# A change to a kernel

A Trainium2 kernel in raw Bass. Each change is traced through the code before it is run; then its result is given, and at the end why.

## The inputs

From the reference program:

~~~python
kernel_name = 'mk_gnn_ffn_d4_gnn_r32_f2af26'
~~~

The reference program's inputs, by name, type and shape:

~~~text
x: float32 [625, 256]
src: int32 [10000]
dst: int32 [10000]
edge_attr_128: float32 [10000, 128]
edge_attr_18: float32 [10000, 18]
edge_attr_256: float32 [10000, 256]
edge_attr_54: float32 [10000, 54]
L0_gnn_w_f1a: float32 [54, 64]
L0_gnn_w_f1b: float32 [64, 256]
L0_gnn_w_f2a: float32 [18, 64]
L0_gnn_w_f2b: float32 [64, 256]
L0_gnn_c1_wl: float32 [256, 256]
L0_gnn_c1_bl: float32 [256]
L0_gnn_c1_wr: float32 [256, 256]
L0_gnn_c2_wl: float32 [256, 256]
L0_gnn_c2_bl: float32 [256]
L0_gnn_c2_wr: float32 [256, 256]
L0_gnn_lin1_w: float32 [256, 256]
L0_gnn_lin1_b: float32 [256]
L0_gnn_lin2_w: float32 [256, 256]
L0_gnn_lin2_b: float32 [256]
L0_gnn_cat_w: float32 [512, 256]
L0_gnn_cat_b: float32 [256]
L0_gnn_gn_w: float32 [256]
L0_gnn_gn_b: float32 [256]
L0_gnn_gn_ms: float32 [256]
L0_ffn_Wr: float32 [256, 8]
L0_ffn_br: float32 [8]
L0_ffn_W1: float32 [8, 256, 512]
L0_ffn_b1: float32 [8, 512]
L0_ffn_W2: float32 [8, 512, 256]
L0_ffn_b2: float32 [8, 256]
L0_ffn_gamma: float32 [256]
L0_ffn_beta: float32 [256]
L1_gnn_Wn: float32 [256, 256]
L1_gnn_bn: float32 [256]
L1_gnn_We: float32 [256, 128]
L1_gnn_be: float32 [256]
L1_gnn_attn: float32 [1, 1, 256]
L1_ffn_Wr: float32 [256, 8]
L1_ffn_br: float32 [8]
L1_ffn_W1: float32 [8, 256, 256]
L1_ffn_b1: float32 [8, 256]
L1_ffn_g1: float32 [8, 256]
L1_ffn_be1: float32 [8, 256]
L1_ffn_m1: float32 [8, 256]
L1_ffn_v1: float32 [8, 256]
L1_ffn_W2: float32 [8, 256, 256]
L1_ffn_b2: float32 [8, 256]
L1_ffn_g2: float32 [8, 256]
L1_ffn_be2: float32 [8, 256]
L1_ffn_m2: float32 [8, 256]
L1_ffn_v2: float32 [8, 256]
L1_ffn_Wo: float32 [8, 256, 256]
L1_ffn_bo: float32 [8, 256]
L2_gnn_W1: float32 [256, 128]
L2_gnn_b1: float32 [128]
L2_gnn_g1: float32 [128]
L2_gnn_be1: float32 [128]
L2_gnn_W2: float32 [128, 64]
L2_gnn_b2: float32 [64]
L2_gnn_g2: float32 [64]
L2_gnn_be2: float32 [64]
L2_gnn_Wfc: float32 [448, 256]
L2_gnn_bfc: float32 [256]
L2_ffn_gate_w: float32 [256, 16]
L2_ffn_gate_b: float32 [16]
L2_ffn_w1: float32 [16, 256, 512]
L2_ffn_b1: float32 [16, 512]
L2_ffn_w2: float32 [16, 512, 256]
L2_ffn_b2: float32 [16, 256]
L2_ffn_gamma: float32 [256]
L2_ffn_beta: float32 [256]
L3_gnn_W_l: float32 [256, 256]
L3_gnn_b_l: float32 [256]
L3_gnn_W_r: float32 [256, 256]
L3_gnn_ln_gamma: float32 [256]
L3_gnn_ln_beta: float32 [256]
L3_ffn_W_fx: float32 [256, 512]
L3_ffn_b_fx: float32 [512]
L3_ffn_W_x: float32 [256, 512]
L3_ffn_b_x: float32 [512]
L3_ffn_W_slice: float32 [64, 64]
L3_ffn_b_slice: float32 [64]
L3_ffn_W_q: float32 [64, 64]
L3_ffn_W_k: float32 [64, 64]
L3_ffn_W_v: float32 [64, 64]
L3_ffn_W_out: float32 [512, 256]
L3_ffn_b_out: float32 [256]
L3_ffn_temperature: float32 [1, 8, 1, 1]
~~~

## The kernel

This version passes the check below. Parts that the changes do not touch are left out, as marked.

~~~python
from contextlib import ExitStack
import numpy as np
import concourse.bass as bass
from concourse import mybir
F32 = mybir.dt.float32
BF16 = mybir.dt.bfloat16
F16 = mybir.dt.float16
I32 = mybir.dt.int32
ALU = mybir.AluOpType
ACT = mybir.ActivationFunctionType
AX = mybir.AxisListType
N, C, E = 625, 256, 10000
P, KC = 128, C // 128
# ... lines 14 to 47 left out
    def do(self, ins, sem=None):
        self(ins, sem)
        self.settle()
class Memory:
    def __init__(self, nc, ctx):
        def sb(name, shape, dt=F32):
            return ctx.enter_context(nc.sbuf_tensor(name, shape, dt))
# ... lines 55 to 69 left out
        self.srci = sb("srci", [TP, ET], I32)
        self.dsti = sb("dsti", [TP, ET], I32)
# ... lines 72 to 81 left out
        self.end_rows = nc.dram_tensor("end_rows", (3, ET, TP), F16, kind="Internal").ap()
        self.words = sb("words", [1, NQ // 2], I32)
# ... lines 84 to 90 left out
class Stage:
# ... lines 92 to 103 left out
    def sb(self, name, shape, dt=F32):
        return self.ctx.enter_context(self.nc.sbuf_tensor(f"{self.name}_{name}", shape, dt))
    def credit(self, eng, *names):
        for name in names:
            eng.nop(nofuse=True).then_inc(self.sem(name), 1)
# ... lines 109 to 136 left out
def setup(nc, m, A):
    with ExitStack() as ctx:
        st = Stage(nc, ctx, "setup")
        ramp = st.sb("ramp", [P, 640], I32)
        pint = st.sb("pint", [P, 1], I32)
        block = ctx.enter_context(nc.Block())
        @block.sync
        def _(sp):
            sp.dma_start(m.x[:, :, :], A["x"].rearrange("(t p) c -> p t c", p=TP)).then_inc(st.sem("loads"), 16)
            sp.dma_start(m.cols[:, :], A["cols"]).then_inc(st.sem("loads"), 16)
            sp.dma_start(m.rows[:, :], A["rows"][None, :].to_broadcast([P, NROW])).then_inc(st.sem("loads"), 16)
# ... lines 148 to 169 left out
def l0_gnn(nc, m, A):
    names = ["c1_wl", "c1_wr", "c2_wl", "c2_wr", "lin1_w", "lin2_w"]
    with ExitStack() as ctx:
# ... lines 173 to 176 left out
        table = nc.dram_tensor("l0_nodes", (N, C), F32, kind="Internal").ap()
# ... lines 178 to 181 left out
        with ExitStack() as inner:
            sb = Stage(nc, inner, "l0e").sb
            idx = sb("idx", [TP, 8], I32)
# ... lines 185 to 194 left out
            def _(sp):
# ... lines 196 to 198 left out
                sp.dma_start(table.rearrange("(t p) c -> p t c", p=TP), m.xn[:, :, :]).then_inc(s("table"), 16)
                with sp.Fori(0, NQ // 2) as i:
                    for h in range(2):
                        sp.wait_ge(s(f"feat_used{h}"), i + 1)
                        sp.dma_start(feat[h][:, :], A["featT"][:, bass.ds(i * 1000 + h * 500, 500)])\
                            .then_inc(s(f"feat{h}"), 16)
                        sp.wait_ge(s(f"quad_used{h}"), i + 1)
                        sp.dma_start(gate[h][:, :, :], gate_d[bass.ds(i * 2 + h, 1)].rearrange("q p u c -> (q p) u c"))\
# ... lines 207 to 209 left out
            def _(pool):
                steps = Steps(pool, s("pool"))
                norm_pool(nc, m, pool, st, steps)
                pool.wait_ge(s("table"), 16)
                with pool.Fori(0, NQ // 2) as i:
                    for h in range(2):
                        pool.wait_ge(s(f"quad_used{h}"), i + 1)
                        pool.nop(nofuse=True)
                        nc.gpsimd.tensor_copy(idx[:, 4 * h:4 * h + 4], m.srci[:, bass.ds(i * 8 + 4 * h, 4)])\
                            .then_inc(s("idx"), 1)
                        pool.wait_ge(s("idx"), i * 2 + (h + 1))
                        pool.nop(nofuse=True)
                        for u in range(4):
                            pool.indirect_dma_start(
                                out=xg[h][:, u, :], out_offset=None, in_=table,
                                in_offset=bass.IndirectOffsetOnAxis(ap=idx[:, 4 * h + u:4 * h + u + 1], axis=0),
# ... lines 226 to 235 left out
            def _(dve):
# ... lines 237 to 239 left out
                with dve.Fori(0, NQ // 2) as i:
                    word = word_of(dve, m, i)
                    for h in range(2):
                        dve.wait_ge(s(f"msg_used{h}"), i + 1)
                        for t in range(NT):
                            with dve.If(has(word, h, t)):
                                nc.vector.tensor_tensor(oh[h][:, :, t * TP:(t + 1) * TP],
                                                        m.iota16[0:TP, t * TP:(t + 1) * TP].unsqueeze(1).to_broadcast([TP, 4, TP]),
                                                        m.dst16[:, bass.ds(i * 8 + 4 * h, 4)].unsqueeze(2).to_broadcast([TP, 4, TP]),
# ... lines 249 to 412 left out
def l0_ffn(nc, m, A):
    NE, F, FK = 8, 512, 4
    ROWLEN = 2052
    CAPACITY = float(int(np.ceil(N * 1.25 / NE)))
    with ExitStack() as ctx:
        st = Stage(nc, ctx, "l0f")
        s, sb = st.sem, st.sb
# ... lines 420 to 430 left out
        row_idx = sb("row_idx", [P, 2], I32)
# ... lines 432 to 441 left out
        def _(pool):
            steps = Steps(pool, s("pool"))
            norm_pool(nc, m, pool, st, steps)
            for j in range(2):
                pool.wait_ge(s("chosen"), j + 1)
                pool.indirect_dma_start(out=expert[j][:, :], out_offset=None, in_=A["l0f_experts"],
                                        in_offset=bass.IndirectOffsetOnAxis(ap=row_idx[:, j:j + 1], axis=0))\
# ... lines 449 to 472 left out
        def _(dve):
# ... lines 474 to 476 left out
            steps.do(nc.vector.tensor_reduce(xsum[:, :], m.xnT[:, :, :], AX.X, ALU.add))
# ... lines 478 to 481 left out
            def softmax_top(n, logits):
                steps.do(nc.vector.tensor_reduce(c[:, 2:3], logits, AX.X, ALU.max))
# ... lines 484 to 498 left out
            for j in range(2):
                steps.do(nc.vector.tensor_reduce(c[:, 4 + j:5 + j], left, AX.X, ALU.max))
                steps.do(nc.vector.tensor_scalar(r[:, 10, :], left, c[:, 4 + j:5 + j], -1000.0, ALU.is_equal, ALU.mult))
                steps.do(nc.vector.tensor_tensor(r[:, 10, :], r[:, 10, :], m.iota[:, 0:NE], ALU.add))
                steps.do(nc.vector.tensor_reduce(c[:, 6 + j:7 + j], r[:, 10, :], AX.X, ALU.min))
# ... lines 504 to 578 left out
def word_of(eng, m, i):
    return eng.value_load(m.words[0:1, bass.ds(i, 1)], min_val=0, max_val=1023)
def has(word, h, t):
    return (word & (1 << (NT * h + t))) > 0
def edges(nc, m, A):
    with ExitStack() as ctx:
        st = Stage(nc, ctx, "edg")
        s, sb = st.sem, st.sb
# ... lines 587 to 607 left out
        def _(sp):
# ... lines 609 to 613 left out
            sp.dma_start(srow[:, :], m.end_rows[0].rearrange("t p -> (t p)")[None, :].to_broadcast([TP, E])).then_inc(s("srow"), 16)
            with sp.Fori(0, NQ // 2) as i:
                for h in range(2):
                    sp.wait_ge(s(f"ea_used{h}"), i + 1)
                    sp.dma_start(ea[h][:, :, :], ea_d[bass.ds(i * 2 + h, 1)].rearrange("q p u c -> (q p) u c"))\
                        .then_inc(s(f"ea{h}"), 16)
        @block.gpsimd
        def _(pool):
            st.credit(pool, "ea_used0", "ea_used1")
            pool.wait_ge(s("vrow"), 2)
            with pool.Fori(0, NQ // 2) as i:
                for h in range(2):
                    pool.wait_ge(s(f"ea{h}"), (i + 1) * 16)
                    pool.wait_ge(s(f"prod_used{h}"), i + 1)
                    nc.gpsimd.tensor_tensor(prod[h][:, :, :], ea[h][:, :, :],
                                            vrow[:, :].unsqueeze(1).to_broadcast([TP, 4, P]), ALU.mult)\
# ... lines 630 to 647 left out
        def _(dve):
# ... lines 649 to 652 left out
            for j, (n, ends) in enumerate((("src", m.src), ("dst", m.dst))):
# ... lines 654 to 657 left out
                steps.do(nc.vector.tensor_reduce(place[:, j, :], above[:, 1:NT, :].rearrange("p t e -> p e t"), AX.X, ALU.add))
                steps.do(nc.vector.scalar_tensor_tensor(place[:, j, :], place[:, j, :], -float(TP), ends[:, :], ALU.mult, ALU.add),
                         s("places"))
            steps(nc.vector.tensor_reduce(per_quad[:, :, :].rearrange("p q t -> p t q"),
                                          m.inside["dst"][:, :, :].rearrange("p t (q u) -> p t q u", u=4), AX.X, ALU.add), s("per_group"))
# ... lines 663 to 667 left out
            steps.do(nc.vector.tensor_tensor(bits[:, :, :], bits[:, :, :],
                                             power[:, :].unsqueeze(1).to_broadcast([1, NQ // 2, 2 * NT]), ALU.mult))
            with nc.allow_low_precision("sums of powers of two under 1024"):
                steps(nc.vector.tensor_reduce(m.words[:, :], bits[:, :, :], AX.X, ALU.add), s("tables"))
# ... lines 672 to 675 left out
            dve.wait_ge(s("tables"), 1)
            with dve.Fori(0, NQ // 2) as i:
                word = word_of(dve, m, i)
                for h in range(2):
                    dve.wait_ge(s(f"oh_used{h}"), i + 1)
                    for u in range(4):
                        nc.vector.tensor_scalar(ohs[h][:, u, :], m.iota16[0:TP, 0:N], m.src[:, bass.ds(i * 8 + (4 * h + u), 1)],
                                                None, ALU.is_equal).then_inc(s("ohs"), 1)
                    for t in range(NT):
                        with dve.If(has(word, h, t)):
                            nc.vector.tensor_tensor(ohd[h][:, :, t * TP:(t + 1) * TP],
                                                    m.iota16[0:TP, t * TP:(t + 1) * TP].unsqueeze(1).to_broadcast([TP, 4, TP]),
                                                    m.dst16[:, bass.ds(i * 8 + 4 * h, 4)].unsqueeze(2).to_broadcast([TP, 4, TP]),
                                                    ALU.is_equal)
                    dve.wait_ge(s(f"ea_used{h}"), i + 2)
                    nc.vector.tensor_reduce(m.score_e[:, bass.ds(i * 8 + 4 * h, 4)], prod[h][:, :, :], AX.X, ALU.add)\
# ... lines 692 to 695 left out
        def _(pe):
# ... lines 697 to 715 left out
            pe.wait_ge(s("tables"), 1)
# ... lines 717 to 741 left out
def l1_gnn(nc, m, A):
# ... lines 743 to 745 left out
    with ExitStack() as ctx:
        st = Stage(nc, ctx, "l1g")
        s, sb = st.sem, st.sb
        arow_d = nc.dram_tensor("l1_scores", (ET, TP), F32, kind="Internal").ap()
        table = nc.dram_tensor("l1_nodes", (N, C), F32, kind="Internal").ap()
# ... lines 751 to 763 left out
        idx = sb("idx", [TP, 8], I32)
# ... lines 765 to 779 left out
        def _(sp):
            sp.dma_start(wnT[:, :, :], A["wnT"].rearrange("p (k n) -> p k n", k=KC)).then_inc(s("w"), 16)
            row = lambda n: m.end_rows[n].rearrange("t p -> (t p)")[None, :].to_broadcast([TP, E])
            sp.wait_ge(s("hs"), NT)
            sp.dma_start(table.rearrange("(t p) c -> p t c", p=TP), hs[:, :, :]).then_inc(s("table"), 16)
# ... lines 785 to 790 left out
            with sp.Fori(0, E // (5 * CH)) as i:
                for h in range(5):
                    sp.wait_ge(s(f"max_done{h}"), i + 1)
                    sp.dma_start(arow[h],
                                 arow_d.rearrange("t p -> (t p)")[bass.ds(i * (5 * CH) + h * CH, CH)][None, :].to_broadcast([TP, CH]))\
                        .then_inc(s(f"arow{h}"), 16)
        @block.gpsimd
        def _(pool):
            steps = Steps(pool, s("pool"))
            norm_pool(nc, m, pool, st, steps)
            pool.wait_ge(s("table"), 16)
            with pool.Fori(0, NQ // 2) as i:
                for h in range(2):
                    pool.wait_ge(s(f"kept{h}"), i + 1)
                    pool.nop(nofuse=True)
                    nc.gpsimd.tensor_copy(idx[:, 4 * h:4 * h + 4], m.srci[:, bass.ds(i * 8 + 4 * h, 4)]).then_inc(s("idx"), 1)
                    pool.wait_ge(s("idx"), i * 2 + (h + 1))
                    pool.nop(nofuse=True)
                    for u in range(4):
                        pool.indirect_dma_start(
                            out=hg[h][:, u, :], out_offset=None, in_=table,
                            in_offset=bass.IndirectOffsetOnAxis(ap=idx[:, 4 * h + u:4 * h + u + 1], axis=0),
                        ).then_inc(s(f"hg{h}"), 16)
        @block.scalar
        def _(act):
# ... lines 816 to 822 left out
            def keep(first, last):
                with act.Fori(first, last) as i:
                    for h in range(2):
                        act.wait_ge(s(f"hg{h}"), (i + 1) * 64)
                        act.nop(nofuse=True)
                        nc.scalar.activation(G[:, bass.ds(i * 8 + 4 * h, 4), 0:C], hg[h][:, :, :], ACT.Copy)\
# ... lines 829 to 834 left out
        def _(dve):
# ... lines 836 to 847 left out
            def picked(n, bank, turn):
# ... lines 849 to 851 left out
                steps.do(nc.vector.tensor_tensor(sel[n].rearrange("p e (j t) -> p e j t", t=NT), values,
                                                 m.inside[n][:, :, :].rearrange("p t e -> p e t").unsqueeze(2).to_broadcast([TP, ET, 3, NT]),
                                                 ALU.mult))
                steps.do(nc.vector.tensor_reduce(got[:, :], sel[n], AX.X, ALU.add))
# ... lines 856 to 867 left out
            with dve.Fori(0, E // (5 * CH)) as i:
                for h in range(5):
                    word = word_of(dve, m, i * 5 + h)
                    dve.wait_ge(s(f"arow{h}"), (i + 1) * 16)
                    for t in range(NT):
                        edges_of_t = (word & ((1 << t) | (1 << (NT + t)))) > 0
                        with dve.If(edges_of_t) as branch:
                            nc.vector.tensor_scalar(off[:, :], drow[:, bass.ds(i * (5 * CH) + h * CH, CH)], dcol[:, t:t + 1],
                                                    -BIG, ALU.not_equal, ALU.mult).then_inc(s("off"), 1)
                            dve.wait_ge(s("off"), i * (10 * NT) + (2 * (h * NT + t) + 1))
                            dve.nop(nofuse=True)
# ... lines 879 to 881 left out
                            dve.nop(nofuse=True)
                        with dve.Else():
                            dve.nop(nofuse=True).then_inc(s("off"), 2)
# ... lines 885 to 890 left out
            with dve.Fori(0, NQ // 2) as i:
                word = word_of(dve, m, i)
                for h in range(2):
                    dve.wait_ge(s(f"woh_used{h}"), i + 1)
                    for t in range(NT):
                        with dve.If(has(word, h, t)):
                            for u in range(4):
                                nc.vector.tensor_scalar(woh[:, h, u, t * TP:(t + 1) * TP], m.iota[0:TP, t * TP:(t + 1) * TP],
                                                        m.dst[:, bass.ds(i * 8 + (4 * h + u), 1)],
                                                        w[:, bass.ds(i * 8 + (4 * h + u), 1)], ALU.is_equal, ALU.mult)
# ... lines 901 to 913 left out
        def _(pe):
# ... lines 915 to 947 left out
            with pe.Fori(0, NQ // 2) as i:
                word = word_of(pe, m, i)
                for h in range(2):
                    pe.wait_ge(s(f"kept{h}"), i + 2)
                    pe.wait_ge(s(f"woh{h}"), i + 1)
                    for t in range(NT):
                        with pe.If(has(word, h, t)):
                            for u in range(4):
                                nc.tensor.matmul(m.ps[0:TP, t, 0:C + 1], woh[:, h, u, t * TP:(t + 1) * TP],
                                                 G[:, bass.ds(i * 8 + (4 * h + u), 1), :].rearrange("p a c -> p (a c)"),
# ... lines 958 to 960 left out
class Experts:
    def __init__(self, hidden):
# ... lines 963 to 972 left out
        self.uses = [len(range(b, len(self.units), 8)) for b in range(8)]
        self.at = {u: k for k, u in enumerate(self.units)}
    def before(self, k, i):
        return i * self.uses[k % 8] + (k // 8 + 1)
    def left(self, k, i):
        return i * self.uses[k % 8] + (k // 8 + 2)
    def after(self, k, i):
        return i * self.uses[k % 8] + (k // 8 + 1)
# ... lines 981 to 984 left out
    def load(self, sp, s, i, bufs, source, again=True):
        for layer in range(len(self.hidden) + 1):
            for e in range(2):
                if again:
                    k = self.last_reader(layer, e)
                    sp.wait_ge(s(f"made{k % 8}"), self.after(k, i) - self.uses[k % 8])
                sp.dma_start(bufs[layer][e][:, :], source[bass.ds(i * 2 + e, 1), layer].rearrange("a p n -> (a p) n"))\
# ... lines 992 to 1016 left out
    def scalar(self, nc, m, act, s, i, hT, coef):
        for k, (layer, e, part, c) in enumerate(self.units):
            if layer < len(self.hidden):
# ... lines 1020 to 1022 left out
                act.nop(nofuse=True)
                nc.scalar.activation(hT[layer][e][:, c, a:b], m.ps[:, k % 8, 0:b - a], ACT.Relu, bias=bias, scale=scale)\
                    .then_inc(s(f"free{k % 8}"), 1)
    def vector(self, nc, m, dve, s, i, gate, acc):
        final = len(self.hidden)
        for k, (layer, e, t, _) in enumerate(self.units):
            if layer == final:
                dve.wait_ge(s(f"made{k % 8}"), self.after(k, i))
                j = self.at[(final, 1 - e, t, 0)]
                dve.wait_ge(s(f"free{j % 8}"), self.left(j, i) - (self.uses[j % 8] if e == 0 else 0))
                nc.vector.scalar_tensor_tensor(acc[:, t, :], m.ps[0:TP, k % 8, 0:C], gate[:, t, bass.ds(i * 2 + e, 1)],
# ... lines 1034 to 1060 left out
def l1_ffn(nc, m, A):
    NE = 8
    plan = Experts([2, 2])
    with ExitStack() as ctx:
        st = Stage(nc, ctx, "l1f")
        s, sb = st.sem, st.sb
# ... lines 1067 to 1099 left out
        def coef(layer, e, c):
            return coefs[:, 2 * layer, bass.ds(e * 2 + c, 1)], coefs[:, 2 * layer + 1, bass.ds(e * 2 + c, 1)]
# ... lines 1102 to 1111 left out
        def _(dve):
# ... lines 1113 to 1117 left out
            steps.do(nc.vector.tensor_reduce(top[:, :], score[:, :, :], AX.X, ALU.max))
            steps(nc.vector.tensor_tensor(score[:, :, :], score[:, :, :], top[:, :].unsqueeze(2).to_broadcast([TP, NT, NE]),
                                          ALU.subtract), s("exp_in"))
            dve.wait_ge(s("exp_out"), 1)
            steps.do(nc.vector.tensor_reduce(tot[:, :], gate[:, :, :], AX.X, ALU.add))
            steps.do(nc.vector.reciprocal(top[:, :], tot[:, :]))
            steps(nc.vector.tensor_tensor(gate[:, :, :], gate[:, :, :], top[:, :].unsqueeze(2).to_broadcast([TP, NT, NE]),
# ... lines 1125 to 1129 left out
            for b in range(8):
                dve.wait_ge(s(f"free{b}"), plan.uses[b] * (NE // 2) + 1)
# ... lines 1132 to 1146 left out
        s, sb = st.sem, st.sb
# ... lines 1148 to 1198 left out
            steps = Steps(dve, s("dve"))
            for t in range(NT):
                steps(nc.vector.tensor_copy(adj[:, t, :], m.count[:, t, :]))
            steps.settle()
            for t in range(NT):
                steps(nc.vector.tensor_tensor(adj[:, t, t * TP:(t + 1) * TP], adj[:, t, t * TP:(t + 1) * TP],
                                              m.ident[0:TP, 0:TP], ALU.add), s("adj"))
            norm_vector(nc, m, dve, st, steps)
            dve.wait_ge(s("dinv"), 1)
            for t in range(NT):
                steps(nc.vector.tensor_scalar(diag[:, t, :], m.ident[0:TP, 0:TP], dinv[:, t:t + 1], None, ALU.mult), s("diag"))
            dve.wait_ge(s("dinvT"), 2)
            dve.wait_ge(s("w"), 32)
            for n, d in enumerate(dims):
                bias, gam, bet = [m.col("L2_gnn_" + x)[:, 0:1] for x in ("b1", "g1", "be1")] if n == 0 else \
                    [b2[:, x:x + 1] for x in range(3)]
                for i, (a, b) in enumerate(HALF):
                    dve.wait_ge(s(f"o_made{n}"), i + 1)
                    steps.do(nc.vector.tensor_tensor(o[n][0:d, a:b], m.ps[0:d, 1 + i, 0:b - a], dinvT[0:d, a:b], ALU.mult))
                    steps.do(nc.vector.tensor_scalar(o[n][0:d, a:b], o[n][0:d, a:b], bias, None, ALU.add))
                for t in range(NT):
                    steps(nc.vector.bn_stats(bst[0:d, t, :], o[n][0:d, t * TP:(t + 1) * TP]))
                steps.settle()
                steps(nc.vector.bn_aggr(bmv[0:d, :], bst[0:d, :, :].rearrange("p t s -> p (t s)")), s("bn_var"))
                dve.wait_ge(s("bn_rstd"), n + 1)
                steps.do(nc.vector.tensor_tensor(bt[0:d, 2:3], bt[0:d, 1:2], gam, ALU.mult))
                steps.do(nc.vector.tensor_tensor(bt[0:d, 4:5], bmv[0:d, 0:1], bt[0:d, 2:3], ALU.mult))
                steps(nc.vector.tensor_tensor(bt[0:d, 3:4], bet, bt[0:d, 4:5], ALU.subtract), s("bn_coef"))
                if n == 0:
                    dve.wait_ge(s("xT"), 1)
            for t in range(NT):
                dve.wait_ge(s("fc_made"), t + 1)
                steps.do(nc.vector.tensor_scalar(res[:, t, :], m.ps[0:TP, 3 + t, 0:C], 0.0, None, ALU.max))
                steps(nc.vector.tensor_tensor(m.x[:, t, :], m.x[:, t, :], res[:, t, :], ALU.add))
            steps.settle()
        @block.tensor
        def _(pe):
            pe.wait_ge(s("adj"), NT)
            for d in range(NT):
                for t in range(NT):
                    ins = nc.tensor.matmul(m.ps[0:TP, 5, d:d + 1], adj[:, t, d * TP:(d + 1) * TP], m.ones[0:TP, 0:1],
                                           start=t == 0, stop=t == NT - 1)
            ins.then_inc(s("deg_made"), 1)
            norm_tensor(nc, m, pe, st)
            pe.wait_ge(s("xnT_done"), XNT)
            pe.wait_ge(s("w"), 32)
            pe.wait_ge(s("diag"), NT)
            for t in range(NT):
                b, c = (1, t * TP) if t < 4 else (2, 0)
                ins = nc.tensor.matmul(m.ps[:, b, c:c + TP], m.ones[0:TP, :], diag[:, t, :], start=True, stop=True)
                if t >= 3:
                    ins.then_inc(s("dinvT_made"), 1)
            for t in range(NT):
                for k in range(KC):
                    ins = nc.tensor.matmul(m.ps[0:TP, 3 + t, 0:D1], m.xnT[:, k, t * TP:(t + 1) * TP], w1[:, k, :],
                                           start=k == 0, stop=k == KC - 1)
                ins.then_inc(s("h_made0"), 1)
            for n, (d, h) in enumerate(((D1, h1), (D2, h2))):
                if n == 1:
                    pe.wait_ge(s("xT"), 1)
                    for t in range(NT):
                        nc.tensor.matmul(m.ps[0:TP, 3 + t, 0:D2], xT[0][:, t * TP:(t + 1) * TP], w2[:, :], start=True,
                                         stop=True).then_inc(s("h_made1"), 1)
                pe.wait_ge(s(f"h{n}"), NT)
                pe.wait_ge(s("dinvT"), 2)
                for i, (a, b) in enumerate(HALF):
                    for t in range(NT):
                        ins = nc.tensor.matmul(m.ps[0:d, 1 + i, 0:b - a], h[:, t, :], adj[:, t, a:b], start=t == 0,
                                               stop=t == NT - 1)
                    ins.then_inc(s(f"o_made{n}"), 1)
            pe.wait_ge(s("xT"), 2)
            for t in range(NT):
                cols = slice(t * TP, (t + 1) * TP)
                parts = [(m.xnT[:, 0, cols], wfc[:, 0, :]), (m.xnT[:, 1, cols], wfc[:, 1, :]), (xT[0][:, cols], wfc[:, 2, :]),
                         (xT[1][0:D2, cols], wfc[0:D2, 3, :]), (m.ones[0:1, 0:TP], m.row("L2_gnn_bfc", 1))]
                for j, (lhsT, rhs) in enumerate(parts):
                    ins = nc.tensor.matmul(m.ps[0:TP, 3 + t, 0:C], lhsT, rhs, start=j == 0, stop=j == 4)
                ins.then_inc(s("fc_made"), 1)
def l2_ffn(nc, m, A):
    NE, NB = 16, 26
# ... lines 1279 to 1285 stand in the diff
        w1 = [sb(f"w1{h}", [P, 1024]) for h in range(2)]
        w2 = [sb(f"w2{h}", [P, 1024]) for h in range(2)]
        empty = sb("empty", [P, C])
        xb = [sb(f"xb{h}", [P, C]) for h in range(2)]
        xT = [sb(f"xT{h}", [P, KC, P]) for h in range(2)]
        hT = [sb(f"hT{h}", [P, 4, P]) for h in range(2)]
        yb = [sb(f"yb{h}", [P, C]) for h in range(2)]
        yg = sb("yg", [TP, 2, NT, C])
        score = sb("score", [TP, NT, NE])
        left = sb("left", [TP, NT, NE])
        pick = sb("pick", [TP, 2, NT, NE])
        at = sb("at", [TP, 2, NT, NE])
        low = sb("low", [TP, NT, NE])
        top = sb("top", [TP, 8, NT])
        gate = sb("gate", [TP, NT, NE])
        gateT = sb("gateT", [NE, N])
        chosen = sb("chosen", [TP, NT, NE], BF16)
        lower = sb("lower", [TP, TP], BF16)
        all16 = sb("all16", [TP, TP], BF16)
        blocks = sb("blocks", [TP, NE])
        ends = [sb(f"ends{v}", [TP, NE]) for v in range(2)]
        first = sb("first", [TP, NE])
        slot = sb("slot", [TP, 2, NT])
        slot_i = sb("slot_i", [TP, 2, NT], I32)
        after = sb("after", [1, NB, NE])
        owner = sb("owner", [1, NB])
        table = sb("table", [1, 2, NB], I32)
        acc = sb("acc", [TP, NT, C])
        z = sb("z", [TP, NT, C])
        block = ctx.enter_context(nc.Block())
        def expert_of(eng, b):
            return eng.value_load(table[0:1, 0, bass.ds(b, 1)], min_val=0, max_val=NE - 1)
        def used(eng, b):
            return eng.value_load(table[0:1, 1, bass.ds(b, 1)], min_val=0, max_val=1) > 0
        @block.sync
        def _(sp):
# ... lines 1322 to 1328 stand in the diff
                for h in range(2):
                    e = expert_of(sp, i * 2 + h)
                    with sp.If(used(sp, i * 2 + h)):
                        for l, (w, last_use) in enumerate(((w1, "h_made1"), (w2, "y_made"))):
# ... lines 1333 to 1338 stand in the diff
            st.credit(pool, "yb_free0", "yb_free1")
            steps(nc.gpsimd.memset(empty[:, :], 0.0), s("empty"))
            norm_pool(nc, m, pool, st, steps)
            pool.wait_ge(s("cleared"), 16)
            pool.wait_ge(s("slots"), 1)
            for t in range(NT):
                for j in range(2):
                    pool.indirect_dma_start(out=xs_d, out_offset=bass.IndirectOffsetOnAxis(ap=slot_i[:, j, t:t + 1], axis=0),
# ... lines 1347 to 1366 stand in the diff
                                            in_offset=bass.IndirectOffsetOnAxis(ap=slot_i[:, j, t:t + 1], axis=0))\
                        .then_inc(s(f"yg{t}"), 16)
            pool.wait_ge(s("z_stats"), NT)
            steps.do(nc.gpsimd.tensor_scalar(m.veps[0:TP, :], m.mv[:, :, 1], 1e-5, None, ALU.add))
            steps(nc.gpsimd.tensor_tensor(m.rstd[0:TP, :], m.veps[0:TP, :], m.mhalf[0:TP, 0:NT], ALU.pow), s("z_rstd"))
        @block.scalar
        def _(act):
            st.credit(act, "hT0", "hT1")
            norm_scalar(nc, m, act, st)
            act.wait_ge(s("exp_in"), 1)
# ... lines 1377 to 1382 stand in the diff
                    with act.If(used(act, i * 2 + h)):
                        for c in range(4):
                            if c % 2 == 0:
                                act.wait_ge(s(f"h_made{c // 2}{h}"), i + 2)
# ... lines 1387 to 1392 stand in the diff
                return ap.unsqueeze(2).to_broadcast([TP, NT, NE])
            steps = Steps(dve, s("dve"))
            st.credit(dve, "y_taken0", "y_taken1")
            steps(nc.vector.memset(all16[:, :], 1.0))
            steps(nc.vector.tensor_scalar(lower[:, :], m.iota16[0:TP, 0:TP], m.pcol[0:TP, :], None, ALU.is_gt), s("lower"))
            norm_vector(nc, m, dve, st, steps)
            dve.wait_ge(s("scores"), NT)
            steps.do(nc.vector.tensor_copy(score[:, :, :], m.ps[0:TP, 3, 0:NT * NE].rearrange("p (t e) -> p t e", t=NT)))
            iota = m.iota[0:TP, 0:NE].unsqueeze(1).to_broadcast([TP, NT, NE])
            src = score
            for j in range(2):
                steps.do(nc.vector.tensor_reduce(top[:, j, :], src[:, :, :], AX.X, ALU.max))
                steps.do(nc.vector.tensor_tensor(low[:, :, :], src[:, :, :], wide(top[:, j, :]), ALU.is_equal))
                steps.do(nc.vector.tensor_scalar(low[:, :, :], low[:, :, :], -1000.0, None, ALU.mult))
                steps.do(nc.vector.tensor_tensor(low[:, :, :], low[:, :, :], iota, ALU.add))
                steps.do(nc.vector.tensor_reduce(top[:, 4 + j, :], low[:, :, :], AX.X, ALU.min))
                steps.do(nc.vector.tensor_tensor(pick[:, j, :, :], low[:, :, :], wide(top[:, 4 + j, :]), ALU.is_equal))
                if j == 0:
                    steps.do(nc.vector.tensor_scalar(low[:, :, :], pick[:, 0, :, :], -1e30, None, ALU.mult))
                    steps.do(nc.vector.tensor_tensor(left[:, :, :], score[:, :, :], low[:, :, :], ALU.add))
                    src = left
            steps(nc.vector.tensor_tensor(chosen[:, :, :], pick[:, 0, :, :], pick[:, 1, :, :], ALU.add), s("chosen"))
            steps(nc.vector.tensor_tensor(top[:, 2, :], top[:, 1, :], top[:, 0, :], ALU.subtract), s("exp_in"))
            dve.wait_ge(s("ranked"), 1)
            nodes = m.ps[0:TP, 7, 0:NE]
            steps.do(nc.vector.tensor_scalar(blocks[:, :], nodes, 0.5, None, ALU.is_ge))
            for k in range(1, NT):
                steps.do(nc.vector.scalar_tensor_tensor(blocks[:, :], nodes, k * P + 0.5, blocks[:, :], ALU.is_ge, ALU.add))
            src, d = blocks, 1
            while d < NE:
                dst = ends[1] if src is ends[0] else ends[0]
                steps(nc.vector.tensor_copy(dst[:, 0:d], src[:, 0:d]))
                steps.do(nc.vector.tensor_tensor(dst[:, d:NE], src[:, d:NE], src[:, 0:NE - d], ALU.add))
                src, d = dst, 2 * d
            end = src
            steps.do(nc.vector.tensor_tensor(first[:, :], end[:, :], blocks[:, :], ALU.subtract))
            steps.do(nc.vector.scalar_tensor_tensor(low[:, :, :], first[:, :].unsqueeze(1).to_broadcast([TP, NT, NE]), float(P),
                                                    m.ps[0:TP, 6, 0:NT * NE].rearrange("p (t e) -> p t e", t=NT), ALU.mult, ALU.add))
            for j in range(2):
                steps(nc.vector.tensor_tensor(at[:, j, :, :], pick[:, j, :, :], low[:, :, :], ALU.mult))
            steps.settle()
            steps.do(nc.vector.tensor_reduce(slot[:, :, :], at[:, :, :, :], AX.X, ALU.add))
            steps(nc.vector.tensor_copy(slot_i[:, :, :], slot[:, :, :]), s("slots"))
            steps.do(nc.vector.tensor_tensor(after[:, :, :], m.iota[0:1, 0:NB].unsqueeze(2).to_broadcast([1, NB, NE]),
                                             end[0:1, :].unsqueeze(1).to_broadcast([1, NB, NE]), ALU.is_ge))
            steps.do(nc.vector.tensor_reduce(owner[:, :], after[:, :, :], AX.X, ALU.add))
            steps(nc.vector.tensor_scalar(table[:, 0, :], owner[:, :], float(NE - 1), None, ALU.min))
            steps.do(nc.vector.tensor_scalar(table[:, 1, :], owner[:, :], NE - 0.5, None, ALU.is_lt), s("tables"))
            dve.wait_ge(s("exp_out"), 1)
            steps.do(nc.vector.tensor_scalar(top[:, 6, :], top[:, 3, :], 1.0, None, ALU.add))
            steps.do(nc.vector.reciprocal(top[:, 7, :], top[:, 6, :]))
            steps.do(nc.vector.tensor_tensor(top[:, 6, :], top[:, 3, :], top[:, 7, :], ALU.mult))
            steps.do(nc.vector.tensor_tensor(low[:, :, :], pick[:, 0, :, :], wide(top[:, 7, :]), ALU.mult))
            steps.do(nc.vector.tensor_tensor(left[:, :, :], pick[:, 1, :, :], wide(top[:, 6, :]), ALU.mult))
            steps(nc.vector.tensor_tensor(gate[:, :, :], low[:, :, :], left[:, :, :], ALU.add), s("gate"))
            def turned(i, h, more):
                dve.wait_ge(s(f"x_turned{h}"), i + (more + 1))
                nc.vector.tensor_copy(xT[h][:, :, :], m.ps[:, h, 0:KC * P].rearrange("p (k n) -> p k n", k=KC))\
                    .then_inc(s(f"xT{h}"), 1)
            turned(0, 0, 1)
            with dve.Fori(0, NB // 2) as i:
                for h in range(2):
                    with dve.If(used(dve, i * 2 + h)):
                        turned(i, 1 - h, h + 1)
                        dve.wait_ge(s(f"y_made{h}"), i + 2)
                        dve.wait_ge(s(f"yb_free{h}"), i + 1)
                        nc.vector.tensor_copy(yb[h][:, :], m.ps[:, 6 + h, 0:C]).then_inc(s(f"y_taken{h}"), 1)
            dve.wait_ge(s("acc"), NT)
            for t in range(NT):
                dve.wait_ge(s(f"yg{t}"), 32)
                for j in range(2):
                    steps.do(nc.vector.scalar_tensor_tensor(acc[:, t, :], yg[:, j, t, :], top[:, 7 - j, t:t + 1], acc[:, t, :],
                                                            ALU.mult, ALU.add))
            for t in range(NT):
                steps(nc.vector.tensor_tensor(z[:, t, :], acc[:, t, :], m.xn[:, t, :], ALU.add))
            steps.settle()
            norm_tail(nc, m, dve, s, steps, z, acc, "L2_ffn_gamma", "L2_ffn_beta")
        @block.tensor
        def _(pe):
            st.credit(pe, *[f"{n}{h}" for n in ("x_turned", "h_made0", "h_made1", "y_made") for h in range(2)])
            norm_tensor(nc, m, pe, st)
            gate_tensor(nc, m, pe, s, wr, NE, "L2_ffn_gate_b", b2)
            pe.wait_ge(s("lower"), 1)
            pe.wait_ge(s("chosen"), 1)
            for t in range(NT):
                for u in range(t + 1):
                    nc.tensor.matmul(m.ps[0:TP, 6, t * NE:(t + 1) * NE], (lower if u == t else all16)[:, :], chosen[:, u, :],
                                     start=u == 0, stop=u == t)
            for u in range(NT):
                ins = nc.tensor.matmul(m.ps[0:TP, 7, 0:NE], all16[:, :], chosen[:, u, :], start=u == 0, stop=u == NT - 1)
            ins.then_inc(s("ranked"), 1)
            pe.wait_ge(s("slots"), 1)
            gate_turn(nc, m, pe, s, gate, gateT, NE, b2)
            pe.wait_ge(s("acc"), NT)
            def turn(i, h, more):
                pe.wait_ge(s(f"xb{h}"), i * 16 + 16 * more)
                for k in range(KC):
                    ins = nc.tensor.transpose(m.ps[:, h, k * P:(k + 1) * P], xb[h][:, k * P:(k + 1) * P], m.ident[:, :])
                ins.then_inc(s(f"x_turned{h}"), 1)
            turn(0, 0, 1)
            with pe.Fori(0, NB // 2) as i:
                for h in range(2):
                    with pe.If(used(pe, i * 2 + h)):
                        pe.wait_ge(s(f"w0{h}"), (i + 1) * 16)
                        pe.wait_ge(s(f"xT{h}"), i + 1)
                        pe.wait_ge(s(f"hT{h}"), i * 4 + 1)
                        for c in range(4):
                            for k in range(KC):
                                ins = nc.tensor.matmul(m.ps[:, 2 + c // 2 * 2 + h, (c % 2) * P:(c % 2 + 1) * P],
                                                       w1[h][:, (k * 4 + c) * P:(k * 4 + c + 1) * P], xT[h][:, k, :],
                                                       start=k == 0, stop=k == KC - 1)
                            if c % 2:
                                ins.then_inc(s(f"h_made{c // 2}{h}"), 1)
                        turn(i, 1 - h, h + 1)
                        pe.wait_ge(s(f"w1{h}"), (i + 1) * 16)
                        pe.wait_ge(s(f"y_taken{h}"), i + 1)
                        for c in range(4):
                            pe.wait_ge(s(f"hT{h}"), i * 4 + (c + 2))
                            ins = nc.tensor.matmul(m.ps[:, 6 + h, 0:C], hT[h][:, c, :], w2[h][:, c * C:(c + 1) * C],
                                                   start=c == 0, stop=c == 3)
                        ins.then_inc(s(f"y_made{h}"), 1)
def norm_tail(nc, m, dve, s, steps, z, other, gamma, beta, extra=None):
    for t in range(NT):
        steps(nc.vector.bn_stats(m.stats[:, t, :], z[:, t, :]))
    steps.settle()
    for t in range(NT):
        steps(nc.vector.bn_aggr(m.mv[:, t, :], m.stats[:, t, :]), s("z_stats"))
    if extra is not None:
        for t in range(NT):
            steps(nc.vector.tensor_tensor(m.x[:, t, :], m.x[:, t, :], extra[:, t, :], ALU.add))
    dve.wait_ge(s("z_rstd"), 1)
# ... lines 1524 to 1537 left out
        s, sb = st.sem, st.sb
# ... lines 1539 to 1605 left out
def l3_ffn(nc, m, A):
    NH, D, G = 8, 64, 64
    SCALE = D ** -0.5
    with ExitStack() as ctx:
        st = Stage(nc, ctx, "l3f")
        s, sb = st.sem, st.sb
# ... lines 1612 to 1673 left out
        def _(dve):
# ... lines 1675 to 1677 left out
            for c in range(KC):
                dve.wait_ge(s("wc_made"), c + 1)
                steps(nc.vector.tensor_tensor(wc[:, c, :, :], m.ps[:, 3 + c, :].rearrange("p (h g) -> p h g", h=NH),
                                              itemp[:, :].unsqueeze(2).to_broadcast([P, NH, G]), ALU.mult), s("wc"))
            dve.wait_ge(s("bc_made"), 1)
            steps.do(nc.vector.tensor_tensor(bc[:, :, :], m.ps[0:1, 5, :].rearrange("p (h g) -> p h g", h=NH),
                                             m.row("L3_ffn_b_slice", 1).unsqueeze(1).to_broadcast([1, NH, G]), ALU.add))
            steps(nc.vector.tensor_tensor(bc[:, :, :], bc[:, :, :], itemp[0:1, :].unsqueeze(2).to_broadcast([1, NH, G]),
                                          ALU.mult), s("wc"))
            norm_vector(nc, m, dve, st, steps)
            for t in range(NT):
                dve.wait_ge(s("logits"), t + 1)
                lg = m.ps[0:TP, (3, 4, 5, 6, 7)[t], :].rearrange("p (h g) -> p h g", h=NH)
                steps.do(nc.vector.tensor_reduce(mx[:, t, :], lg, AX.X, ALU.max))
                steps(nc.vector.tensor_tensor(sw[:, t, :, :], lg, mx[:, t, :].unsqueeze(2).to_broadcast([TP, NH, G]),
                                              ALU.subtract), s("sw_in"))
            for t in range(NT):
                dve.wait_ge(s("sw_exp"), t + 1)
                steps.do(nc.vector.tensor_reduce(mx[:, t, :], sw[:, t, :, :], AX.X, ALU.add))
                steps.do(nc.vector.reciprocal(rs[:, t, :], mx[:, t, :]))
                steps(nc.vector.tensor_tensor(sw[:, t, :, :], sw[:, t, :, :], rs[:, t, :].unsqueeze(2).to_broadcast([TP, NH, G]),
# ... lines 1699 to 1711 left out
            steps.do(nc.vector.tensor_reduce(amx[:, :], lg, AX.X, ALU.max))
            steps(nc.vector.tensor_tensor(at[:, :, :], lg, amx[:, :].unsqueeze(2).to_broadcast([G, NH, G]), ALU.subtract), s("at_in"))
            dve.wait_ge(s("at_exp"), 1)
            steps.do(nc.vector.tensor_reduce(amx[:, :], at[:, :, :], AX.X, ALU.add))
            steps.do(nc.vector.reciprocal(amx[:, :], amx[:, :]))
            steps(nc.vector.tensor_tensor(at[:, :, :], at[:, :, :], amx[:, :].unsqueeze(2).to_broadcast([G, NH, G]), ALU.mult), s("at"))
# ... lines 1718 to 1859 left out
def kernel(**inputs):
# ... lines 1861 to 1864 left out
    A = {n: nc.dram_tensor("in_" + n, a.shape, mybir.dt.from_np(a.dtype), kind="ExternalInput").ap()
         for n, a in arrays.items()}
    out = nc.dram_tensor("out_x", (N, C), F32, kind="ExternalOutput").ap()
# ... lines 1868 to 1870 left out
~~~

## The check

Each version is built for the chip and then run in the instruction-level simulator with its race detector on. The run must end, and the outputs must be finite and agree with the reference within bounds. A version can fail by a data race, a semaphore race, a deadlock, NaN or inf, wrong values, a read of memory that it has not written, or a refusal by the build. The simulator fills memory that was never written with NaN and refuses most reads of bytes that still belong to an earlier tile.

## Change 1, to the kernel above

~~~diff
--- before.py
+++ after.py
@@ -1279,7 +1279,7 @@
     with ExitStack() as ctx:
         st = Stage(nc, ctx, "l2f")
         s, sb = st.sem, st.sb
-        xs_d = nc.dram_tensor("l2_sorted", ((NB + 1) * P, C), F32, kind="Internal").ap()
+        xs_d = nc.dram_tensor("l2_sorted", ((NB + 2) * P, C), F32, kind="Internal").ap()
         y_d = nc.dram_tensor("l2_results", (NB * P, C), F32, kind="Internal").ap()
         wr = sb("wr", [P, KC, NE])
         b2 = sb("b2", [NE, C])
@@ -1322,7 +1322,7 @@
             sp.dma_start(wr[:, :, :], A["l2f_wr"].rearrange("p (k e) -> p k e", k=KC)).then_inc(s("small"), 16)
             sp.dma_start(b2[:, :], A["L2_ffn_b2"]).then_inc(s("small"), 16)
             sp.wait_ge(s("empty"), 1)
-            sp.dma_start(xs_d.rearrange("(b p) c -> p b c", p=P), empty[:, :].unsqueeze(1).to_broadcast([P, NB + 1, C]))\
+            sp.dma_start(xs_d.rearrange("(b p) c -> p b c", p=P), empty[:, :].unsqueeze(1).to_broadcast([P, NB + 2, C]))\
                 .then_inc(s("cleared"), 16)
             sp.wait_ge(s("tables"), 1)
             with sp.Fori(0, NB // 2) as i:
@@ -1333,6 +1333,9 @@
                             sp.wait_ge(s(f"{last_use}{h}"), i + 1)
                             sp.dma_start(w[h][:, :], A["l2f_w"][bass.ds(e, 1), l].rearrange("a p n -> (a p) n"))\
                                 .then_inc(s(f"w{l}{h}"), 16)
+                        sp.nop(nofuse=True).then_inc(s("no_results"), 16)
+                    with sp.Else():
+                        sp.dma_start(y_d[bass.ds((i * 2 + h) * P, P), :], empty[:, :]).then_inc(s("no_results"), 16)
         @block.gpsimd
         def _(pool):
             steps = Steps(pool, s("pool"))
@@ -1347,20 +1350,15 @@
                                             in_=m.xn[:, t, :], in_offset=None).then_inc(s("sorted"), 16)
             pool.wait_ge(s("sorted"), 160)
             pool.wait_ge(s("tables"), 1)
-            pool.dma_start(xb[0][:, :], xs_d[0:P, :]).then_inc(s("xb0"), 16)
+            pool.nop(nofuse=True).then_inc(s("rows_sorted"), 1)
             with pool.Fori(0, NB // 2) as i:
                 for h in range(2):
                     with pool.If(used(pool, i * 2 + h)):
-                        pool.wait_ge(s(f"x_turned{1 - h}"), i + (h + 1))
-                        pool.dma_start(xb[1 - h][:, :], xs_d[bass.ds((i * 2 + (h + 1)) * P, P), :]).then_inc(s(f"xb{1 - h}"), 16)
                         pool.wait_ge(s(f"y_taken{h}"), i + 2)
                         pool.dma_start(y_d[bass.ds((i * 2 + h) * P, P), :], yb[h][:, :]).then_inc(s(f"y_out{h}"), 16)
                         pool.wait_ge(s(f"y_out{h}"), i * 16 + 16)
                         pool.nop(nofuse=True).then_inc(s(f"yb_free{h}"), 1)
-                    with pool.Else():
-                        pool.dma_start(y_d[bass.ds((i * 2 + h) * P, P), :], empty[:, :]).then_inc(s(f"y_out{h}"), 16)
-            for h in range(2):
-                pool.wait_ge(s(f"y_out{h}"), 16 * (NB // 2))
+            pool.wait_ge(s("no_results"), 16 * NB)
             for t in range(NT):
                 for j in range(2):
                     pool.indirect_dma_start(out=yg[:, j, t, :], out_offset=None, in_=y_d,
@@ -1377,6 +1375,9 @@
             nc.scalar.activation(top[:, 3, :], top[:, 2, :], ACT.Exp).then_inc(s("exp_out"), 1)
             gate_scalar(nc, m, act, s, gateT, acc, NE)
             act.wait_ge(s("tables"), 1)
+            act.wait_ge(s("rows_sorted"), 1)
+            for h in range(2):
+                act.dma_start(xb[h][:, :], xs_d[h * P:(h + 1) * P, :]).then_inc(s(f"xb{h}"), 16)
             with act.Fori(0, NB // 2) as i:
                 for h in range(2):
                     e = expert_of(act, i * 2 + h)
@@ -1387,6 +1388,8 @@
                                 act.nop(nofuse=True)
                             nc.scalar.activation(hT[h][:, c, :], m.ps[:, 2 + c // 2 * 2 + h, (c % 2) * P:(c % 2 + 1) * P], ACT.Relu,
                                                  bias=m.col("L2_ffn_b1")[:, bass.ds(e * 4 + c, 1)]).then_inc(s(f"hT{h}"), 1)
+                        act.wait_ge(s(f"x_turned{h}"), i + 2)
+                        act.dma_start(xb[h][:, :], xs_d[bass.ds((i * 2 + (h + 2)) * P, P), :]).then_inc(s(f"xb{h}"), 16)
         @block.vector
         def _(dve):
             def wide(ap):
~~~

### Trace

1. Hunks in order.
- `xs_d`: from (NB+1)·P to (NB+2)·P rows, 3456 to 3584 with NB = 26 and P = 128.
- Clearing DMA: source repeat goes from 27 to 28.
- Sync loop: a nop adding 16 to `no_results` for a used block; an `Else` DMA zeroing the block of `y_d`, adding 16.
- Pool: `rows_sorted` +1 replaces the first `xb[0]` load. The loop's `xb[1 - h]` load, its `x_turned` wait, the `Else` write and the final `y_out` waits go; `no_results` ≥ 416 is new.
- Scalar: waits `rows_sorted`, loads `xb[0]` and `xb[1]`.
- Scalar loop: after the four activations, waits `x_turned{h}` ≥ i+2 and loads block 2i+h+2 into `xb[h]`.

2. Bounds. At i=12, h=1 the load starts at row 27·128 = 3456 and ends at 3584, exactly the new size. The clear covers 28 blocks: `(b p) c -> p b c` gives [128, 28, 256], the same shape as the broadcast source. No unwritten row is read.

3. Are `xs_d` reads on Scalar ordered after the scatter? Pool waits `cleared` ≥ 16 before its ten scatters, then `sorted` ≥ 160, the whole total, and only then runs `pool.nop(nofuse=True).then_inc(s("rows_sorted"), 1)`. The nop trails semaphore waits rather than unfinished engine work. Scalar's `act.wait_ge(s("rows_sorted"), 1)` therefore covers clear and scatter.

4. `xb` counts. The credit makes both `x_turned` values 1. The initial loads bring `xb0` and `xb1` to 16. `turn(0, 0, 1)` needs `xb0` ≥ 16 and raises `x_turned0` to 2.
- Block 0: Scalar needs `x_turned0` ≥ 2, loads block 2, `xb0` reaches 32. PE's `turn(0, 1, 1)` needs `xb1` ≥ 16 and makes `x_turned1` 2.
- Block 1: Scalar needs `x_turned1` ≥ 2, loads block 3, `xb1` reaches 32. PE's `turn(0, 0, 2)` needs `xb0` ≥ 32.
- Middle, i=5, h=0: Scalar needs `x_turned0` ≥ 7, met by the turn in block 9; it loads block 12 and `xb0` reaches 112. PE's turn in block 11 needs 5·16+32 = 112.
Each refill follows the transpose that read the old bytes, and that transpose had waited for the preceding DMA's full count. One DMA per semaphore is in flight during the loop.

5. Could this cycle? Scalar in block b waits for the turn PE made in block b−1. That turn needs a load made in block b−2, or an initial one. The activations depend on h matmuls, which PE issues before its next turn. All dependencies point backwards, so there is no deadlock.

6. `no_results`. Each of 26 blocks takes one arm and adds 16, so 416 is reachable only with every contribution. Shared use by several DMAs in flight is harmless for a wait on the total. The zero writes read `empty`, and Sync waited for `empty`. Used and unused blocks of `y_d` are disjoint rows. The Trainium skill's DMA page, "DMA: Bandwidth & Descriptors", asks for a dedicated semaphore that is 0 at first DMA use. Here U nops (U = number of used blocks) put it at 16·U before the first DMA. Whether the simulator enforces that rule is not shown; the arithmetic itself is sound.

7. Removed waits. The `y_out` waits of 208 covered used and unused blocks. Used blocks are still covered by `pool.wait_ge(s(f"y_out{h}"), i * 16 + 16)` inside the loop, and used blocks come first, so the counts have no holes before them. Unused blocks are covered by 416. The removed Pool `x_turned` wait guarded only the removed load. The gathers into `yg` are ordered.

8. What about the last loads? Take U used blocks. Scalar in block U−1 issues the load of block U+1 into `xb[(U+1) % 2]`. PE's last turn, also in block U−1, transposes block U. Example U = 18: the last Scalar trip is i=8, h=1. It waits `x_turned1` ≥ 10 and loads block 19 into `xb[1]`, taking `xb1` to 160. PE's last wait on `xb1` was in block 16, i=8, h=0: 8·16+16 = 144. Nothing waits for 160. In the old code the prefetch ran only one block ahead, and PE's last turn consumed it.

9. Is that load ordered some other way? After the loop, Scalar's remaining printed work has no `xb` wait; neither Pool, Vector nor PE waits on `xb` again. The final `no_results` and `y_out` counts say nothing about a DMA issued by Scalar. The skill's DMA page states that only the full semaphore count means that all data landed, and that placing two DMAs on the same queue is not a substitute for waiting on the first one's semaphore. `xb` belongs to this stage's `ExitStack`, so its bytes and its `xb{h}` semaphore are released while the write is formally unordered. A following stage that allocates over `xb[h]` writes bytes with a pending DMA write beside them. How the stage end drains queues or clears semaphores, and where the next stage places its buffers, is in left-out lines.

10. In time the stray load has a long margin: the last `y_d` write, ten gathers, the combine and the tail norm follow it. Wrong numbers or NaN are therefore unlikely; only the race detector would object.

11. Operand legality: Scalar may issue a plain DRAM to SBUF copy, both sides F32. The shape is [128, 256], and the offset expression uses the loop register, as Pool's did. Sync's `Else` copy is likewise plain.

12. Weighing: counts, bounds and ordering inside the stage hold. The fault is the unwaited prefetch of block U+1, present on every run, whose write has no order against the next stage's use of the same SBUF bytes. The mixed nop and DMA increments on `no_results` rank behind it. The forecast leans to a data race reported at reuse of `xb`, with real doubt because the stage boundary is not printed.

Verdict before the run: it fails with a data race (chance of passing: 42 in 100).

### Result

The version failed with a semaphore race.

~~~text
SemaphoreRace: Pool (I-6294) clears semaphore 142:l2f_xb0 from 160 to 0 but is not ordered after these increments of it, which may then land after it:
  Activation (I-5731) (incremented it to 160)
~~~

## Trying a fix

Steps 8 and 9 found the unwaited load. `l2f_xb0` at 160 is the initial 16 plus nine even-block refills; with U = 17, Activation's last refill brings block 18. Pool's clear needs a runtime-count wait, which Pool's used arm can supply without holding Scalar.

~~~diff
--- before.py
+++ after.py
@@ -1358,4 +1358,5 @@
                         pool.dma_start(y_d[bass.ds((i * 2 + h) * P, P), :], yb[h][:, :]).then_inc(s(f"y_out{h}"), 16)
                         pool.wait_ge(s(f"y_out{h}"), i * 16 + 16)
+                        pool.wait_ge(s(f"xb{h}"), i * 16 + 32)
                         pool.nop(nofuse=True).then_inc(s(f"yb_free{h}"), 1)
             pool.wait_ge(s("no_results"), 16 * NB)
~~~

Used block 2i+h brings `xb{h}` to exactly 16·i+32, so Pool now waits for every refill, the last included, before the stage ends. A refill beyond that count follows a PE turn which waited for it, so the wait cannot race. Scalar's refill never needs the `yb_free` of its own block, so no cycle appears. The risk left is a second fault behind this message, perhaps over the mixed increments of `no_results`. Chance of passing: 87 in 100.

The patched version passed the check.

The run confirms that the semaphore race is gone and that the mixed increments on `no_results` raise no error in this check; the patched version was not run on a chip. The patch cures the fault: Pool now waits for each refill's full count. `yb_free{h}` now waits for the refill as well, but this adds no new order between the refill and later blocks of the loop: PE's `turn` in the next block already waits for the same count, and the `y_made` and `y_taken` that Pool's next block and Vector's next use of `yb_free{h}` depend on come after that turn. The order that is new is the one for the last used block, whose refill has no such turn.

## Why change 1 failed

The deciding rule comes from the message: a clear must be ordered after every earlier increment of the semaphore. Here Scalar's last load, which no engine waits for, leaves its own increment outside that order. Before the change Pool's load ran one block ahead, and PE's `turn` in the same block waited for it, the last one included.

On a chip nothing orders the late increment or the late write to `xb[0]`. An increment after the clear would leave a wrong starting count. Much work separates the load from the clear, so actual damage is unclear and not run.

The trace in hindsight. Steps 8 and 9 reached the unconsumed load, and step 9 even said of the buffer that "its bytes and its `xb{h}` semaphore are released while the write is formally unordered". Step 9 then followed only the SBUF bytes into the next stage and left the clearing of semaphores to left-out lines, and step 12 narrowed the forecast to those bytes: "a data race reported at reuse of `xb`". That assumed a later stage places a buffer there and is caught first.

The printed `.then_inc(s(f"xb{h}"), 16)` with no later wait leaves the semaphore itself unsettled. That needs no guess about buffer placement and comes due when the semaphore is cleared.

Step 8's example of 18 used blocks is correct arithmetic but would strand `xb1`: block 17's turn then waits for the last count of `xb0`. The reported semaphore fits 17.

The second item, nop and DMA increments mixed on `no_results`, stands unchanged in the patched version, so the check does not object to it.

To carry over. When a prefetch is moved further ahead, or its last load may go unused, compare each load semaphore's final count with the largest value that any engine waits for on it before the clear. If the last load is issued by Scalar or Sync and no wait ordered before the clear covers its increment, the clear races with it, whether or not a later stage reuses the buffer.
